# A change to a kernel

A Trainium2 kernel in raw Bass. Each change is traced through the code before it is run; then its result is given, and at the end why.

## The inputs

From the reference program:

~~~python
kernel_name = 'mk_perceiver_d1_seqx_r4_2daf17'
~~~

The reference program's inputs, by name, type and shape:

~~~text
x: float32 [64, 32, 256]
ctx_1024: float32 [64, 257, 256]
L0_xattn_Wq: float32 [256, 256]
L0_xattn_bq: float32 [256]
L0_xattn_Wk: float32 [256, 256]
L0_xattn_bk: float32 [256]
L0_xattn_Wv: float32 [256, 256]
L0_xattn_bv: float32 [256]
L0_xattn_Wr: float32 [256, 256]
L0_xattn_br: float32 [256]
L0_attn_W_q: float32 [32, 256]
L0_attn_W_k: float32 [32, 256]
L0_attn_gain: float32 [256]
L0_attn_bias: float32 [256]
L0_attn_log_mix: float32 []
L0_attn_log_scale: float32 []
L0_ffn_Wr: float32 [256, 8]
L0_ffn_W1: float32 [8, 256, 1024]
L0_ffn_b1: float32 [8, 1024]
L0_ffn_W2: float32 [8, 1024, 256]
L0_ffn_b2: float32 [8, 256]
~~~

## The kernel

This version passes the check below. Parts that the changes do not touch are left out, as marked.

~~~python
from contextlib import ExitStack
import numpy as np
import concourse.bass as bass
from concourse import mybir
F32 = mybir.dt.float32
BF16 = mybir.dt.bfloat16
I32 = mybir.dt.int32
ALU = mybir.AluOpType
ACT = mybir.ActivationFunctionType
AX = mybir.AxisListType
B, T, D, C = 64, 32, 256, 257
P = 128
DC = D // P
TOK = B * T
NG = TOK // P
# ... lines 16 to 18 left out
E, F = 8, 1024
FC = F // P
H = 32
NBLK = TOK // P + E - 1
# ... lines 23 to 34 stand in the diff
ROUND = float(3 << 22)
# ... lines 36 to 41 left out
def at_least(eng, sem, count):
    if not isinstance(count, int) or count > 0:
        eng.wait_ge(sem, count)
# ... lines 45 to 48 left out
def upto(value, most):
    return min(value, most) if isinstance(value, int) else value
def groups(k, parity, behind):
    g = 2 * k + parity - behind
# ... lines 53 to 61 stand in the diff
    for s in range(PEELED):
        step(s // 2, s % 2, s // 4, s // 2 % 2)
    with eng.Fori(0, (NG - 2 - PEELED) // 4) as i:
        for k, half, kp in ((3 + 2 * i, 1 + i, 1), (4 + 2 * i, 2 + i, 0)):
# ... lines 66 to 77 left out
def following(j, q, turn):
    return j + 1, (q + 1) % SLOTS, turn + (q + 1) // SLOTS
def perceiver_layer(nc, a, out):
    ctx = ExitStack()
    with ctx:
# ... lines 83 to 110 left out
        tri = sb("tri", [P, P], BF16)
        ones = sb("ones", [P, P], BF16)
# ... lines 113 to 174 left out
        attT = sb("attT", [P, P])
# ... lines 176 to 182 left out
        onehot = sb("onehot", [P, 2, E], BF16)
        so_far = sb("so_far", [P, 3, E], BF16)
        place = sb("place", [P, 4], I32)
# ... lines 186 to 192 left out
        index = sb("index", [P, E])
        base_w = sb("base_w", [P, E], BF16)
        one8 = sb("one8", [P, E])
        LATE = WAVES[-1][1]
        blk_i = sb("blk_i", [P, LATE], I32)
        blk, blk_rows = sb("blk", [P, LATE]), sb("blk_rows", [P, LATE])
        count_e, used_e, m_e, c_e, ends, starts, from_e, took = (
            sb(n, [P, E]) for n in ("count_e", "used_e", "m_e", "c_e", "ends", "starts", "from_e", "took"))
        past, chosen, picked = (sb(n, [P, LATE, E]) for n in ("past", "chosen", "picked"))
        expert, row_f = (sb(n, [P, LATE]) for n in ("expert", "row_f"))
# ... lines 203 to 216 left out
        p_msg = b5[:, 0:D]
# ... lines 218 to 224 left out
        p_rank = b7[:, D:D + 2 * E]
        p_count = b7[:, D + 2 * E:D + 3 * E]
# ... lines 227 to 242 left out
        S = {n: sem(n) for n in names}
# ... lines 244 to 246 left out
        f_row_ld = [sem(f"f_row_ld{q}") for q in range(SLOTS)]
# ... lines 248 to 262 left out
        def group_of(t, g):
# ... lines 264 to 281 stand in the diff
            def made(ins):
# ... lines 283 to 285 left out
            def keep(t, pattern, base, mult, cmp, fill):
                made(pool.affine_select(t, t, pattern, cmp, fill, base=base, channel_multiplier=mult))
# ... lines 288 to 340 left out
            def scatter(q, r0, turn):
                s = r0 // 2
                count = in_register(pool, 16 + 32 * turn)
                settle(pool, S["consts"])
                pool.wait_ge(tokens_st[s], count)
                pool.tensor_copy(token_now[:, r0:r0 + 2], token_all[:, bass.ds(2 * q, 2)]).then_inc(S["token_r"], 1)
                count = in_register(pool, q + 1)
                settle(pool, S["consts"])
                pool.wait_ge(S["place_r"], count)
                pool.wait_ge(S["token_r"], count)
                pool.wait_ge(tokens_st[1 - s], 16)
                for i in range(2):
                    pool.indirect_dma_start(by_expert, bass.IndirectOffsetOnAxis(ap=place[:, r0 + i:r0 + i + 1], axis=0),
                                            token_now[:, r0 + i:r0 + i + 1], None).then_inc(tokens_st[s], 16)
# ... lines 355 to 358 left out
                pool.tensor_copy(so_far[:, 0, :], so_far[:, 2, :]).then_inc(S["count_r"], 1)
                settle(pool, S["consts"])
                pool.wait_ge(S["count_r"], 3 * q + 1)
                pool.tensor_tensor(so_far[:, 1, :], so_far[:, 0, :], onehot[:, 0, :], ALU.add).then_inc(S["count_r"], 1)
                pool.wait_ge(S["count_r"], 3 * q + 2)
                pool.tensor_tensor(so_far[:, 2, :], so_far[:, 1, :], onehot[:, 1, :], ALU.add).then_inc(S["count_r"], 1)
            def gather(j):
                at_least(pool, f_y_st[j % 2], 16 * (j // 2 - 1))
                pool.wait_ge(token_ld[j % SLOTS], 16 * (j // SLOTS + 1))
                w = max(w for w in range(len(WAVES)) if FIRSTS[w] <= j)
                rows = by_token if w == len(WAVES) - 1 else by_token[0:WAVES[w][0] * P, :]
                pool.indirect_dma_start(f_row[:, j % SLOTS, :], None, rows,
                                        bass.IndirectOffsetOnAxis(ap=token_i[:, j:j + 1], axis=0)
                                        ).then_inc(f_row_ld[j % SLOTS], 16)
            def store(j):
                pool.wait_ge(S["f_y_cp"], j + 1)
                pool.indirect_dma_start(out_v, bass.IndirectOffsetOnAxis(ap=token_i[:, j:j + 1], axis=0),
                                        f_out[:, j % 2, :], None, bounds_check=TOK - 1, oob_is_err=False
# ... lines 377 to 389 stand in the diff
                        pool.wait_ge(S["khat_last_r"], 1)
                    settle(pool, S["consts"])
                    at_least(pool, S["scoresA"], g - 1)
                    pool.tensor_copy(khat[b][:, :, :, CF], khat_last[:, :, bass.ds(g * BG, BG)]
# ... lines 394 to 399 stand in the diff
                    settle(pool, S["consts"])
# ... lines 401 to 404 left out
                if one:
# ... lines 406 to 410 left out
# ... lines 411 to 419 stand in the diff
                if two:
# ... lines 421 to 423 left out
# ... lines 424 to 441 stand in the diff
                store(j - 3)
            for j in range(NBLK - 3, NBLK):
                store(j)
            pool.wait_ge(f_y_st[0], 16 * ((NBLK + 1) // 2))
            pool.wait_ge(f_y_st[1], 16 * (NBLK // 2))
        @block.sync
        def _(sp):
# ... lines 449 to 467 left out
            def load_w2(e):
                sp.dma_start(W2[:, bass.ds(e, 1)].rearrange("p e c d -> p (e c) d"),
                             a["L0_ffn_W2"][bass.ds(e, 1)].rearrange("e (c p) d -> p (e c) d", p=P)
                             ).then_inc(S["w2_ld"], 16)
# ... lines 472 to 479 left out
            def keep(q, r0):
                sp.wait_ge(S["prob_r"], q + 1)
                for i in range(2):
                    sp.dma_start(by_token[bass.ds((2 * q + i) * P, P), :], rows_out[:, r0 + i, :]
                                 ).then_inc(rows_st[r0 // 2], 16)
            for g in range(2, PEELED):
                next_group(g, g % 2)
                if g % 2:
                    load_w2(g // 2 - 1)
            with sp.Fori(0, (NG - 2 - PEELED) // 4) as i:
# ... lines 490 to 502 stand in the diff
                sp.dma_start(W1[q],
                             a["L0_ffn_W1"][bass.ds(e, 1)].rearrange("e (c p) f -> p (e c) f", p=P)
                             ).then_inc(w1_ld[q], 16)
            def load_tokens(w, j0, j1):
                pairs = WAVES[w][0] // 2
                sp.wait_ge(S["row_r"], w + 1)
                for i in range(2):
                    sp.wait_ge(tokens_st[i], 16 + 32 * ((pairs + 1 - i) // 2))
                    sp.wait_ge(rows_st[i], 16 + 32 * ((pairs + 1 - i) // 2))
                for j in range(j0, j1):
                    at_least(sp, token_ld[j % SLOTS], 16 * (j // SLOTS))
                    r = sp.value_load(row_i[0:1, j:j + 1], min_val=0, max_val=(E + 1) * TOK - P)
                    sp.dma_start(token_i[:, j:j + 1], by_expert[bass.ds(r, P), :]).then_inc(token_ld[j % SLOTS], 16)
            load_tokens(0, 0, FIRSTS[1])
            sp.wait_ge(S["pv"], NG - 1)
            stream_w1(0, 0, 0)
# ... lines 519 to 542 stand in the diff
# ... lines 543 to 548 left out
            def normal(g, dst, mv, rs, rs_r, done):
                v.wait_ge(S[rs_r], g + 1)
                v.tensor_scalar(dst, group_of(X, g), mv[:, 0:1], rs[:, 0:1], ALU.subtract, ALU.mult
                                ).then_inc(S[done], 1)
# ... lines 553 to 629 left out
                v.tensor_tensor(onehot[:], first_w[:], per_group(w_max[:]), ALU.is_equal).then_inc(S["onehot_r"], 1)
            def probability(q, r0):
                v.wait_ge(S["exp_r"], q + 1)
                v.tensor_reduce(e_sum[:], e_exp[:], AX.X, ALU.add).then_inc(S["sum_r"], 1)
                v.wait_ge(S["sum_r"], q + 1)
                v.reciprocal(rows_out[:, r0:r0 + 2, 2 * D:2 * D + 1], e_sum[:].rearrange("p (r o) -> p r o", o=1)
                             ).then_inc(S["prob_r"], 1)
            def places(q, r0, turn):
# ... lines 638 to 646 left out
                v.wait_ge(tokens_st[r0 // 2], 16 + 32 * turn)
                v.scalar_tensor_tensor(place[:, r0:r0 + 2], w_max[:], float(TOK), place_f[:], ALU.mult, ALU.add
                                       ).then_inc(S["place_r"], 1)
            planned = [0]
            def then(ins):
# ... lines 652 to 676 stand in the diff
                if not last:
                    then(v.tensor_scalar(took[:], ends[:], float(n), None, ALU.min))
                    then(v.tensor_scalar(starts[:], starts[:], float(n), None, ALU.min))
                    then(v.tensor_tensor(took[:], took[:], starts[:], ALU.subtract))
                    then(v.tensor_tensor(used_e[:], used_e[:], took[:], ALU.add))
# ... lines 682 to 688 stand in the diff
            def bias2(j, q, turn):
                e = expert_of(j)
                v.wait_ge(f_row_ld[q], 16 * (turn + 1))
                if isinstance(j, int) and j == 0:
                    v.wait_ge(S["b2_ld"], 16)
                v.scalar_tensor_tensor(f_row[:, q, D:2 * D], b2_all[:, bass.ds(e, 1), :].rearrange("p o d -> p (o d)"),
                                       f_row[:, q, 2 * D:2 * D + 1], f_row[:, q, D:2 * D], ALU.mult, ALU.add
                                       ).then_inc(S["f_b2_r"], 1)
            def in_T(j, q, turn):
                v.wait_ge(S["f_inT_tr"], j + 1)
                at_least(v, S["f_h_mm"], 2 * (j - 1))
                v.tensor_copy(f_inT[:, q % 2, :], p_in).then_inc(S["f_inT_cp"], 1)
            def result(j, q, turn):
                settle(v, S["consts"])
                v.wait_ge(S["f_b2_r"], j + 1)
                v.wait_ge(S["f_y_mm"], j + 1)
# ... lines 705 to 733 stand in the diff
# ... lines 734 to 738 left out
                if now:
# ... lines 740 to 742 left out
# ... lines 743 to 749 stand in the diff
                    v.wait_ge(S["ymsg_r"], g + 1)
# ... lines 751 to 756 stand in the diff
                    v.tensor_reduce(nmaxA[:], p_score, AX.X, ALU.max, negate=True).then_inc(S["nmaxA_r"], 1)
                if two:
                    g, b, _ = two
# ... lines 760 to 766 stand in the diff
# ... lines 767 to 769 left out
                if three:
# ... lines 771 to 773 left out
                    v.tensor_scalar(att[:], expB[:], rsumB[:, 0:1], 0.0, ALU.mult, ALU.max).then_inc(S["att_r"], 1)
                if coming:
                    moments(coming[0], st1, mv1, "st1_r", "mv1_r")
                if one:
# ... lines 778 to 785 stand in the diff
                    g, b, _ = four
                    v.wait_ge(S["gelu_r"], g + 1)
                    v.wait_ge(rows_st[kp], 16 + 32 * (half - 1))
                    if isinstance(g, int) and g == 0:
                        v.wait_ge(rows_st[1 - kp], 16)
# ... lines 791 to 796 left out
                if one:
                    g, b, _ = one
                    v.wait_ge(S["pT_tr"], g + 1)
                    at_least(v, S["pv"], g)
# ... lines 801 to 806 stand in the diff
# ... lines 807 to 832 left out
                if three:
# ... lines 834 to 836 left out
                    v.transpose(attT[:], att[:]).then_inc(S["attT_cp"], 1)
                if one:
                    g, b, _ = one
                    v.wait_ge(S["pv"], g + 1)
# ... lines 841 to 848 stand in the diff
# ... lines 849 to 851 left out
                    v.copy_predicated(scoreB[:, b, :], pick[:], p_scoreB).then_inc(S["selected"], 1)
                if four:
                    g, b, _ = four
                    v.wait_ge(S["rs3_r"], g + 1)
                    v.tensor_scalar(row(r4, 0, D), row(r4, D, 2 * D), mv3[:, 0:1], rs3[:, 0:1], ALU.subtract, ALU.mult
                                    ).then_inc(S["xn3_r"], 1)
                if two:
                    g, b, _ = two
# ... lines 860 to 871 stand in the diff
                    whole(now[0], 3)
                    fraction(now[0], 3)
                if three:
                    g, b, _ = three
                    v.wait_ge(S["msg_mm"], g + 1)
                    v.tensor_tensor(y_msg[:], p_msg, gain_msg[:], ALU.mult).then_inc(S["ymsg_r"], 1)
                if one:
                    g, b, _ = one
# ... lines 880 to 897 stand in the diff
                    bias1(*following(j, q, turn))
# ... lines 899 to 905 stand in the diff
# ... lines 906 to 937 left out
            def sine(g, b, u):
                half, r = u // 2, u % 2
# ... lines 940 to 944 left out
            def gelus(j, q, i):
                b = q % 2
                if i == 0:
                    at_least(act, S["f_y_mm"], j - 1)
                    act.wait_ge(S["f_b1_r"], j + 1)
                act.wait_ge(S["f_h_mm"], 2 * j + i + 1)
                for n in range(4 * i, 4 * i + 4):
# ... lines 952 to 965 stand in the diff
                    g, b, _ = three
# ... lines 967 to 970 left out
                if one:
# ... lines 972 to 975 left out
# ... lines 976 to 986 stand in the diff
# ... lines 987 to 990 left out
                if two:
# ... lines 992 to 994 left out
# ... lines 995 to 1001 stand in the diff
                if two:
                    g, b, _ = two
                    act.wait_ge(S["qk_mm"], g + 1)
# ... lines 1005 to 1012 stand in the diff
                    ctx_T_copy(g, 1)
                    sine(g, b, 1)
                    if isinstance(g, int) and g == 0:
# ... lines 1016 to 1028 left out
                if now:
# ... lines 1030 to 1043 stand in the diff
            def transposed(dst, src, done=None):
                k = src.shape[0]
                ins = pe.transpose(dst, src, ident[0:k, 0:k])
                if done:
                    ins.then_inc(S[done], 1)
# ... lines 1049 to 1055 left out
            for dc in range(DC):
                for ec in range(DC):
                    mm = pe.matmul(pK[0][:, dc * D:(dc + 1) * D], WkT[:, ec, dc * P:(dc + 1) * P], Wr[:, ec, :],
# ... lines 1059 to 1075 left out
            for r in range(DC):
                for c in range(DC):
                    mm = pe.matmul(b6[:, r * B:(r + 1) * B], Wkr[:, c, r * P:(r + 1) * P], last_T[:, c, :],
# ... lines 1079 to 1090 left out
            def ctx_project(g, half, r):
                pe.wait_ge(S["ctxT0_cp"], 2 * g + half + 1)
                pe.wait_ge(S["ctxT1_cp"], 2 * g + half + 1)
                at_least(pe, S["turns_r"], 4 * g + 2 * half + r - 1)
                for c in range(DC):
                    mm = pe.matmul(pK[r][:], Wkr[:, c, r * P:(r + 1) * P],
# ... lines 1097 to 1102 stand in the diff
                    transposed(p_in[:, c * P:(c + 1) * P], f_row[:, q, c * P:(c + 1) * P],
                               "f_inT_tr" if c == DC - 1 else None)
            def up(j, q, turn, i):
                if i == 0:
                    pe.wait_ge(S["f_inT_cp"], j + 1)
                    pe.wait_ge(w1_ld[q], 16 * (turn + 1))
                at_least(pe, S["f_gelu"], 2 * (j - 1) + i + 1)
                for n in range(4 * i, 4 * i + 4):
                    for c in range(DC):
                        mm = pe.matmul(pT[i][:, (n % 4) * P:(n % 4 + 1) * P], W1[q][:, c, n * P:(n + 1) * P],
                                       f_inT[:, q % 2, c * P:(c + 1) * P], start=c == 0, stop=c == DC - 1)
                mm.then_inc(S["f_h_mm"], 1)
            def down(j, q, parts):
                e = pe.value_load(expert_i[0:1, bass.ds(j, 1)], min_val=0, max_val=E - 1)
                if isinstance(j, int) and j == 0:
                    pe.wait_ge(S["w2_ld"], 16 * E)
                    pe.wait_ge(S["turns_r"], 4 * NG)
                at_least(pe, S["f_y_cp"], j)
                for i in parts:
                    pe.wait_ge(S["f_gelu"], 2 * j + i + 1)
                    for n in range(4 * i, 4 * i + 4):
                        mm = pe.matmul(p_out, f_hT[q % 2][:, n * P:(n + 1) * P],
                                       W2[:, bass.ds(e, 1), n, :].rearrange("p o d -> p (o d)"),
# ... lines 1126 to 1152 stand in the diff
                    pe.wait_ge(S["xn_r"], g + 1)
                    at_least(pe, S["selected"], g - 2)
# ... lines 1155 to 1158 left out
                if one:
# ... lines 1160 to 1164 left out
                    for r in range(DC):
                        for j in range(BG):
                            mm = pe.matmul(p_score[j * T:(j + 1) * T, :], qT[:, r, j * T:(j + 1) * T],
# ... lines 1168 to 1174 stand in the diff
                    g, b, _ = two
                    pe.wait_ge(S["h_r"], g + 1)
                    pe.wait_ge(S["x1_r"], g + 1)
# ... lines 1178 to 1183 stand in the diff
                    g, b, _ = one
                    pe.wait_ge(S["probsA"], g + 1)
# ... lines 1186 to 1192 stand in the diff
                    at_least(pe, S["xnT_cp"], upto(g + 3, NG))
                    at_least(pe, S["ymsg_r"], g - 1)
                    for c in range(DC):
                        mm = pe.matmul(p_sim, hT[:, c, :], hT[:, c, :], start=c == 0, stop=c == DC - 1)
                    mm.then_inc(S["sim_mm"], 1)
# ... lines 1198 to 1203 stand in the diff
                if one:
                    g, b, _ = one
# ... lines 1206 to 1213 stand in the diff
                        for j in range(BG):
                            mm = pe.matmul(p_o[j * T:(j + 1) * T, :], probsT[:, c, j * T:(j + 1) * T],
# ... lines 1216 to 1228 stand in the diff
                        pe.wait_ge(S["w_ld"], 16 * W_LOADS)
# ... lines 1230 to 1232 left out
                    for r in range(DC):
                        for c in range(DC):
                            mm = pe.matmul(p_q[:, r * P:(r + 1) * P], Wq[:, c, r * P:(r + 1) * P], xnT[:, c, :],
                                           start=c == 0, stop=c == DC - 1)
                    mm.then_inc(S["qproj"], 1)
# ... lines 1238 to 1246 left out
                if four:
                    g, b, _ = four
# ... lines 1249 to 1264 stand in the diff
                    at_least(pe, S["q_r"], upto(2 * g + 4, 2 * NG))
                    at_least(pe, S["qk_cp"], 2 * g)
# ... lines 1267 to 1294 stand in the diff
                up(j, q, turn, 1)
# ... lines 1296 to 1302 stand in the diff
        "L0_attn_log_mix", "L0_attn_log_scale", "L0_ffn_Wr", "L0_ffn_W1", "L0_ffn_b1", "L0_ffn_W2", "L0_ffn_b2"]
# ... lines 1304 to 1320 left out
~~~

## The check

Each version is built for the chip and then run in the instruction-level simulator with its race detector on. The run must end, and the outputs must be finite and agree with the reference within bounds. A version can fail by a data race, a semaphore race, a deadlock, NaN or inf, wrong values, a read of memory that it has not written, or a refusal by the build. The simulator fills memory that was never written with NaN and refuses most reads of bytes that still belong to an earlier tile. The race detector takes semaphore waits and drains, with what follows from them, as order. Queue order serves between TensorE's matmuls and transposes, except in the row-tile case below; on another engine it does not order a compute instruction's write after an earlier compute instruction's read, whatever the distance. It also counts as data races, when nothing orders them, two engines on one PSUM bank and 32-partition quadrant, reads included; two matmuls from different row tiles of one tiling mode into one bank and quadrant; and two Pool instructions in which different Q7 cores both read or both write the same 16 partitions, the cores being counted from each operand's start partition. A wait on an engine's compute instruction covers its earlier compute instructions. Most reads of SBUF or PSUM bytes last written under another tensor's name are refused, padding included.

## Change 1, to the kernel above

~~~diff
--- before.py
+++ after.py
@@ -23,12 +23,9 @@
 TOP = 8
 SLOTS = 4
 ROW = 2 * D + 1
-WAVES = ((10, 3), (14, 4), (NG, 16))
+WAVES = ((10, 3), (12, 2), (14, 2), (NG, 16))
 EARLY = sum(n for _, n in WAVES[:-1])
 FIRSTS = [sum(n for _, n in WAVES[:w]) for w in range(len(WAVES))]
-FILL = {(16, "b2"): 1, (16, "c"): 1, (16, "d"): 1, (16, "e"): 1, (17, "a"): 2, (17, "c"): 1, (17, "d"): 1,
-        (18, "a"): 2, (19, "a"): 2, (19, "e"): 1, (20, "e"): 15}
-FIRST_AT = {(16, "b"): 0, (19, "e"): 1}
 EPS = 1e-5
 INV_2PI = float(1.0 / (2.0 * np.pi))
 TWO_PI = 6.283185
@@ -53,9 +50,9 @@
     if isinstance(g, int) and not 0 <= g < NG:
         return None
     return g, (parity - behind) % 2, k + (parity - behind) // 2
-def pair(k, parity, kp):
+def pair(k, kp):
     q = k - 3
-    if parity or isinstance(q, int) and not 0 <= q < NG // 2:
+    if isinstance(q, int) and not 0 <= q < NG // 2:
         return None
     return q, 2 * ((kp + 1) % 2)
 def run_steps(eng, step):
@@ -264,18 +261,8 @@
             return t[:, bass.ds(g, 1), :].rearrange("p o d -> p (o d)")
         def row(r, lo, hi):
             return rows_out[:, r, lo:hi]
-        def filler(quarter, first):
-            done = [0]
-            def fill(k, parity, place):
-                if not isinstance(k, int):
-                    return
-                at = (2 * k + parity, place)
-                if at in FIRST_AT:
-                    first(FIRSTS[FIRST_AT[at]])
-                for _ in range(FILL.get(at, 0)):
-                    quarter(done[0] // 4, done[0] % 4)
-                    done[0] += 1
-            return fill
+        def ring(j):
+            return j, j % SLOTS, j // SLOTS
         @block.gpsimd
         def _(pool):
             n = [0]
@@ -377,13 +364,11 @@
                                         ).then_inc(f_y_st[j % 2], 16)
             def step(k, parity, half, kp):
                 now, one, two, three, four, coming = (groups(k, parity, n) for n in (0, 1, 2, 3, 4, -1))
-                routed, s = pair(k, parity, kp), 2 * k + parity
-                if parity and pair(k, 0, kp):
-                    q, r0 = pair(k, 0, kp)
-                    scatter(q, r0, half - 2 + kp)
-                if isinstance(k, int) and s == 19:
-                    for j in range(FIRSTS[1], FIRSTS[1] + 3):
-                        gather(j)
+                routed, s = pair(k, kp), 2 * k + parity if isinstance(k, int) else None
+                if s in (17, 19):
+                    scatter(*routed, half - 2 + kp)
+                if s == 18:
+                    gather(4)
                 if now:
                     g, b, _ = now
                     if isinstance(g, int) and g == 0:
@@ -394,6 +379,8 @@
                                      ).then_inc(S["klast_r"], 1)
                 if two:
                     rstd(two[0], mv2, ve2, rs2, "mv2_r", "ve2_r", "rs2_r")
+                if s == 16:
+                    gather(1)
                 if two:
                     g, b, _ = two
                     count = in_register(pool, g - 1)
@@ -411,9 +398,11 @@
                     pool.wait_ge(S["rsumA_r"], counts[0])
                     pool.tensor_scalar(o_norm[:], ctx_last[:, b, :], probs[:, CF:C], rsumA[:, 0:1], ALU.mult, ALU.mult
                                        ).then_inc(S["last_r"], 1)
+                if s == 16:
+                    gather(2)
                 if four:
                     rstd(four[0], mv3, ve3, rs3, "mv3_r", "ve3_r", "rs3_r")
-                if routed:
+                if routed and not parity:
                     count_pair(routed[0])
                 if coming:
                     add_bv(coming[0])
@@ -424,18 +413,24 @@
                     pool.tensor_tensor(hg[:, b, :], h[:, b, :], gain_self[:], ALU.mult).then_inc(S["hg_m"], 1)
                     pool.wait_ge(S["hg_m"], g + 1)
                     pool.tensor_tensor(hg[:, b, :], hg[:, b, :], gbias[:], ALU.add).then_inc(S["hg_r"], 1)
-                if isinstance(k, int) and s == 0:
+                if s == 0:
                     late_constants()
-                if isinstance(k, int) and s == 15:
-                    for j in range(FIRSTS[1]):
-                        gather(j)
-                if isinstance(k, int) and s in (16, 17):
-                    store(s - 16)
-                if isinstance(k, int) and s == 19:
+                if routed and parity and s not in (17, 19):
+                    scatter(*routed, half - 2 + kp)
+                if s == 15:
+                    gather(0)
+                if s == 17:
+                    store(0)
+                    gather(3)
+                if s == 18:
+                    store(1)
+                if s == 19:
                     store(2)
-                    gather(FIRSTS[1] + 3)
+                    gather(5)
+                    gather(6)
+                if s == 20:
+                    scatter(*routed, half - 2 + kp)
             run_steps(pool, step)
-            scatter(NG // 2 - 1, (NG - 2) % 4, NG // 4 - 1)
             store(3)
             for j in range(EARLY, NBLK):
                 gather(j)
@@ -490,13 +485,13 @@
                 for k, r0 in ((3 + 2 * i, 0), (4 + 2 * i, 2)):
                     next_group(2 * k, 0)
                     next_group(2 * k + 1, 1)
+                    load_w2(k - 1)
                     keep(k - 3, r0)
-                    load_w2(k - 1)
             next_group(NG - 2, 0)
+            load_w2(NG // 2 - 2)
             next_group(NG - 1, 1)
+            load_w2(NG // 2 - 1)
             keep(4, 0)
-            load_w2(NG // 2 - 2)
-            load_w2(NG // 2 - 1)
             def stream_w1(j, q, turn):
                 at_least(sp, S["f_h_mm"], 2 * (j - SLOTS + 1))
                 e = sp.value_load(expert_i[0:1, bass.ds(j, 1)], min_val=0, max_val=E - 1)
@@ -519,24 +514,25 @@
             sp.wait_ge(S["scoresA"], NG - 1)
             sp.dma_start(b2_all.rearrange("p e d -> p (e d)"),
                          a["L0_ffn_b2"].rearrange("e d -> (e d)").partition_broadcast(P)).then_inc(S["b2_ld"], 16)
-            sp.wait_ge(f_row_ld[0], 16)
             sp.wait_ge(S["kproj"], 4 * NG)
             stream_w1(1, 1, 0)
             sp.wait_ge(S["khat_r"], 4 * NG)
             stream_w1(2, 2, 0)
             keep(5, 2)
+            load_tokens(1, 3, 5)
+            sp.wait_ge(S["pv"], NG)
+            stream_w1(*ring(3))
+            stream_w1(*ring(4))
             keep(6, 0)
-            load_tokens(1, FIRSTS[1], FIRSTS[2])
-            sp.wait_ge(S["pv"], NG)
-            for j in range(FIRSTS[1], EARLY):
-                stream_w1(j, j % SLOTS, j // SLOTS)
-                if j == SLOTS:
-                    keep(7, 2)
-            load_tokens(2, EARLY, EARLY + SLOTS)
+            load_tokens(2, 5, 7)
+            stream_w1(*ring(5))
+            stream_w1(*ring(6))
+            keep(7, 2)
+            load_tokens(3, EARLY, EARLY + SLOTS)
             for j in range(EARLY, NBLK):
-                stream_w1(j, j % SLOTS, j // SLOTS)
+                stream_w1(*ring(j))
                 if (j - EARLY) % SLOTS == 0 and j + SLOTS < NBLK:
-                    load_tokens(2, j + SLOTS, j + 2 * SLOTS)
+                    load_tokens(3, j + SLOTS, min(j + 2 * SLOTS, NBLK))
         @block.vector
         def _(v):
             def stats(g, st, st_r):
@@ -652,25 +648,27 @@
                 planned[0] += 1
                 ins.then_inc(S["plan"], 1)
                 v.wait_ge(S["plan"], planned[0])
-            def plan(w):
+            def per_block(t, n):
+                return t.rearrange("p (n o) -> p n o", o=1).to_broadcast([P, n, E])
+            def per_expert(t, n):
+                return t.rearrange("p (o e) -> p o e", o=1).to_broadcast([P, n, E])
+            def plan_experts(w):
                 n, j0, last = WAVES[w][1], FIRSTS[w], w == len(WAVES) - 1
-                def per_block(t):
-                    return t.rearrange("p (n o) -> p n o", o=1).to_broadcast([P, n, E])
-                def per_expert(t):
-                    return t.rearrange("p (o e) -> p o e", o=1).to_broadcast([P, n, E])
                 v.wait_ge(S["count_cp"], w + 1)
                 then(v.scalar_tensor_tensor(m_e[:], count_e[:], 1.0 / P, used_e[:], ALU.mult, ALU.subtract))
                 then(v.tensor_scalar(c_e[:], m_e[:], (63.5 if last else -63.5) / P, ROUND, ALU.add, ALU.add))
                 then(v.tensor_scalar(c_e[:], c_e[:], ROUND, None, ALU.subtract))
                 then(v.tensor_tensor_scan(ends[:], one8[:], c_e[:], 0.0, ALU.mult, ALU.add))
-                then(v.tensor_tensor(past[:, 0:n, :], per_block(blk[:, 0:n]), per_expert(ends[:]), ALU.is_ge))
+                then(v.tensor_tensor(past[:, 0:n, :], per_block(blk[:, 0:n], n), per_expert(ends[:], n), ALU.is_ge))
                 then(v.tensor_reduce(expert[:, 0:n], past[:, 0:n, :], AX.X, ALU.add))
                 v.tensor_scalar(expert_i[:, j0:j0 + n], expert[:, 0:n], float(E - 1), None, ALU.min
                                 ).then_inc(S["expert_r"], 1)
+            def plan_rows(w):
+                n, j0, last = WAVES[w][1], FIRSTS[w], w == len(WAVES) - 1
                 then(v.tensor_tensor(starts[:], ends[:], c_e[:], ALU.subtract))
                 then(v.tensor_tensor(from_e[:], used_e[:], starts[:], ALU.subtract))
-                then(v.tensor_tensor(chosen[:, 0:n, :], per_block(expert[:, 0:n]), per_expert(index[:]), ALU.is_equal))
-                then(v.tensor_tensor(picked[:, 0:n, :], chosen[:, 0:n, :], per_expert(from_e[:]), ALU.mult))
+                then(v.tensor_tensor(chosen[:, 0:n, :], per_block(expert[:, 0:n], n), per_expert(index[:], n), ALU.is_equal))
+                then(v.tensor_tensor(picked[:, 0:n, :], chosen[:, 0:n, :], per_expert(from_e[:], n), ALU.mult))
                 then(v.tensor_reduce(row_f[:, 0:n], picked[:, 0:n, :], AX.X, ALU.add))
                 v.scalar_tensor_tensor(row_i[:, j0:j0 + n], row_f[:, 0:n], float(P), blk_rows[:, 0:n],
                                        ALU.mult, ALU.add).then_inc(S["row_r"], 1)
@@ -682,7 +680,11 @@
             def expert_of(j):
                 return v.value_load(expert_i[0:1, bass.ds(j, 1)], min_val=0, max_val=E - 1)
             def bias1(j, q, turn):
+                if isinstance(j, int) and j in FIRSTS:
+                    v.wait_ge(S["expert_r"], FIRSTS.index(j) + 1)
                 e = expert_of(j)
+                if isinstance(j, int) and j == 0:
+                    v.wait_ge(S["b1_cp"], 1)
                 at_least(v, S["f_gelu"], 2 * (j - 1))
                 v.tensor_copy(b1_now[:, q % 2, :], b1_T[:, bass.ds(e, 1), :].rearrange("p o n -> p (o n)")
                               ).then_inc(S["f_b1_r"], 1)
@@ -705,29 +707,16 @@
                 at_least(v, f_y_st[q % 2], 16 * (2 * turn + q // 2))
                 v.scalar_tensor_tensor(f_out[:, q % 2, :], p_out, f_row[:, q, 2 * D:2 * D + 1], f_row[:, q, D:2 * D],
                                        ALU.mult, ALU.add).then_inc(S["f_y_cp"], 1)
-            def first(j):
-                v.wait_ge(S["expert_r"], FIRSTS.index(j) + 1)
-                if j == 0:
-                    v.wait_ge(S["b1_cp"], 1)
-                bias1(j, j % SLOTS, j // SLOTS)
-                in_T(j, j % SLOTS, j // SLOTS)
-            def quarter(j, i):
-                at = j, j % SLOTS, j // SLOTS
-                if i == 2:
-                    if j + 1 not in FIRSTS:
-                        bias1(*following(*at))
-                        in_T(*following(*at))
-                    bias2(*at)
-                if i == 3:
-                    result(*at)
-            fill = filler(quarter, first)
+            def begin(j):
+                bias1(*ring(j))
+                in_T(*ring(j))
+            def end(j):
+                bias2(*ring(j))
+                result(*ring(j))
             def step(k, parity, half, kp):
                 now, one, two, three, four, coming = (groups(k, parity, n) for n in (0, 1, 2, 3, 4, -1))
-                routed, s = pair(k, parity, kp), 2 * k + parity
+                routed, s = pair(k, kp), 2 * k + parity if isinstance(k, int) else None
                 r4 = (2 * kp + parity) % 4
-                fill(k, parity, "a")
-                if isinstance(k, int) and s == 19:
-                    plan(1)
                 if now:
                     ctx_T_copy(now[0], 0)
                 if two:
@@ -743,7 +732,7 @@
                     v.tensor_copy(xnT[:].rearrange("p c n -> p (c n)"), p_xnT).then_inc(S["xnT_cp"], 1)
                 if two:
                     moments(two[0], st2, mv2, "st2_r", "mv2_r")
-                if routed:
+                if s == 20:
                     route(routed[0])
                 if four:
                     g, b, _ = four
@@ -751,6 +740,12 @@
                     v.wait_ge(S["hg_r"], g + 1)
                     at_least(v, S["gelu_r"], g)
                     v.tensor_tensor(y[:], y_msg[:], hg[:, b, :], ALU.add).then_inc(S["y_r"], 1)
+                if s == 16:
+                    begin(0)
+                if s == 18:
+                    route(routed[0])
+                if s == 19:
+                    plan_experts(2)
                 if one:
                     g, b, _ = one
                     v.wait_ge(S["scoresA"], g + 1)
@@ -760,7 +755,8 @@
                     at_least(v, S["msg_mm"], g - 1)
                     at_least(v, S["hg_m"], g - 1)
                     normal(g, h[:, b, :], mv2, rs2, "rs2_r", "h_r")
-                fill(k, parity, "b")
+                if s == 17:
+                    end(0)
                 if three:
                     g, b, _ = three
                     v.wait_ge(S["probsB"], g + 1)
@@ -778,8 +774,18 @@
                     g, b, _ = one
                     v.wait_ge(S["probsA"], g + 1)
                     v.reciprocal(rsumA[:], sumA[:]).then_inc(S["rsumA_r"], 1)
-                if isinstance(k, int) and s == 15:
-                    plan(0)
+                if s == 17:
+                    plan_experts(1)
+                if s == 18:
+                    end(1)
+                if routed and not parity and (s is None or s < 18):
+                    route(routed[0])
+                if routed and parity and s != 19:
+                    probability(*routed)
+                if routed and parity and s not in (17, 19):
+                    places(*routed, half - 2 + kp)
+                if s == 15:
+                    plan_experts(0)
                 if coming:
                     normal_x(coming[0], coming[1])
                 if four:
@@ -801,6 +807,8 @@
                     v.tensor_copy(probsT[:].rearrange("p c n -> p (c n)"), p_pT).then_inc(S["pT_cp"], 1)
                 if four:
                     moments(four[0], st3, mv3, "st3_r", "mv3_r")
+                if s == 19:
+                    plan_rows(2)
                 if two:
                     g, b, _ = two
                     if isinstance(g, int) and g == 0:
@@ -841,8 +849,8 @@
                     v.wait_ge(S["last_r"], g + 1)
                     v.scalar_tensor_tensor(o_norm[:], p_o, rsumA[:, 0:1], o_norm[:], ALU.mult, ALU.add
                                            ).then_inc(S["o_r"], 1)
-                fill(k, parity, "b2")
-                fill(k, parity, "c")
+                if s == 17:
+                    plan_rows(1)
                 if two:
                     g, b, _ = two
                     settle(v, S["consts"])
@@ -860,12 +868,18 @@
                     v.wait_ge(S["selected"], g + 1)
                     v.tensor_reduce(nmaxB[:, b:b + 1], scoreB[:, b, :], AX.X, ALU.max, negate=True
                                     ).then_inc(S["nmaxB_r"], 1)
-                fill(k, parity, "d")
                 if one:
                     g, b, _ = one
                     v.wait_ge(S["oT_tr"], g + 1)
                     at_least(v, S["aproj"], g)
                     v.tensor_copy(o_T[:].rearrange("p c n -> p (c n)"), p_oT).then_inc(S["oT_cp"], 1)
+                if s == 15:
+                    plan_rows(0)
+                if s == 16:
+                    begin(1)
+                if s == 19:
+                    end(2)
+                    begin(4)
                 if now:
                     whole(now[0], 2)
                     fraction(now[0], 2)
@@ -880,18 +894,25 @@
                     v.wait_ge(S["aproj"], g + 1)
                     v.wait_ge(S["xb_r"], g + 1)
                     v.tensor_tensor(group_of(X, g), p_a, group_of(X, g), ALU.add).then_inc(S["x1_r"], 1)
+                if s == 17:
+                    begin(2)
+                if s == 18:
+                    begin(3)
                 if four:
                     g, b, _ = four
-                    if routed:
+                    if s in (16, 18):
                         v.wait_ge(S["rank_mm"], routed[0] + 1)
                     v.wait_ge(S["route_mm"], g + 1)
                     v.tensor_copy(logits[:, b, :], p_route).then_inc(S["logits_r"], 1)
-                if routed:
+                if s == 20:
+                    end(3)
+                if s in (18, 20):
                     probability(*routed)
+                if s in (16, 18, 20):
                     places(*routed, half - 2 + kp)
-                if isinstance(k, int) and s == 20:
-                    plan(2)
-                fill(k, parity, "e")
+                if s == 20:
+                    plan_experts(3)
+                    plan_rows(3)
             run_steps(v, step)
             def late_block(j, q, turn):
                 if not isinstance(j, int) or j + 1 < NBLK:
@@ -899,7 +920,9 @@
                     in_T(*following(j, q, turn))
                 bias2(j, q, turn)
                 result(j, q, turn)
-            first(EARLY)
+            for j in range(4, EARLY):
+                begin(j + 1)
+                end(j)
             run_late(v, late_block)
         @block.scalar
         def _(act):
@@ -952,14 +975,9 @@
                     ins = act.activation(f_hT[b][:, n * P:(n + 1) * P], pT[i][:, (n % 4) * P:(n % 4 + 1) * P],
                                          ACT.Gelu, bias=b1_now[:, b, n:n + 1])
                 ins.then_inc(S["f_gelu"], 1)
-            def quarter(j, i):
-                if i < 2:
-                    gelus(j, j % SLOTS, i)
-            fill = filler(quarter, lambda j: None)
             def step(k, parity, half, kp):
                 now, one, two, three, four = (groups(k, parity, n) for n in (0, 1, 2, 3, 4))
-                routed, s = pair(k, parity, kp), 2 * k + parity
-                fill(k, parity, "a")
+                routed, s = pair(k, kp), 2 * k + parity if isinstance(k, int) else None
                 if now:
                     ctx_T_copy(now[0], 0)
                 if three:
@@ -976,11 +994,10 @@
                     at_least(act, S["rsumA_r"], g)
                     act.activation(probs[:], p_score, ACT.Exp, bias=nmaxA[:, 0:1], accum_out=sumA[:]
                                    ).then_inc(S["probsA"], 1)
-                if routed:
+                if routed and (parity and s != 19 or s in (18, 20)):
                     q, _ = routed
                     act.wait_ge(S["below_r"], q + 1)
                     act.activation(e_exp[:], below[:], ACT.Exp).then_inc(S["exp_r"], 1)
-                fill(k, parity, "b")
                 def gelu_y():
                     g, b, _ = four
                     act.wait_ge(S["y_r"], g + 1)
@@ -995,7 +1012,8 @@
                     act.copy(hT[:].rearrange("p c n -> p (c n)"), p_hT).then_inc(S["hT_cp"], 1)
                 if four and not now:
                     gelu_y()
-                fill(k, parity, "b2")
+                if s in (16, 17, 18, 19):
+                    gelus(s - 16, s % SLOTS, 0)
                 if now:
                     turn(now[0], 0)
                     turn(now[0], 1)
@@ -1005,8 +1023,8 @@
                     at_least(act, S["scoreB_mm"], g)
                     act.mul(qB[:], p_qk[0:H, :], float(H ** -0.5)).then_inc(S["qk_cp"], 1)
                     act.copy(kB[:], p_qk[H:2 * H, :]).then_inc(S["qk_cp"], 1)
-                fill(k, parity, "c")
-                fill(k, parity, "d")
+                if s in (16, 17, 18, 19):
+                    gelus(s - 16, s % SLOTS, 1)
                 if now:
                     g, b, _ = now
                     sine(g, b, 0)
@@ -1030,14 +1048,15 @@
                     g, b, _ = now
                     sine(g, b, 2)
                     sine(g, b, 3)
-                if isinstance(k, int) and s == 1:
+                if s == 1:
                     act.wait_ge(S["b1_tr"], 1)
                     act.copy(b1_T[:].rearrange("p e n -> p (e n)"), p_b1).then_inc(S["b1_cp"], 1)
-                fill(k, parity, "e")
             run_steps(act, step)
             def late_block(j, q, turn):
                 gelus(j, q, 0)
                 gelus(j, q, 1)
+            for j in range(4, EARLY):
+                late_block(*ring(j))
             run_late(act, late_block)
         @block.tensor
         def _(pe):
@@ -1097,6 +1116,10 @@
                                    ctx_T[:, c, half * 512:(half + 1) * 512], start=c == 0, stop=c == DC - 1)
                 mm.then_inc(S["kproj"], 1)
             def in_T(j, q, turn):
+                if isinstance(j, int) and j in FIRSTS:
+                    pe.wait_ge(S["expert_r"], FIRSTS.index(j) + 1)
+                if isinstance(j, int) and j == 0:
+                    pe.wait_ge(S["turns_r"], 4 * NG)
                 pe.wait_ge(f_row_ld[q], 16 * (turn + 1))
                 at_least(pe, S["f_inT_cp"], j)
                 for c in range(DC):
@@ -1126,27 +1149,38 @@
                                        start=n == 0, stop=n == FC - 1, skip_group_check=True)
                 if 1 in parts:
                     mm.then_inc(S["f_y_mm"], 1)
-            def first(j):
-                pe.wait_ge(S["expert_r"], FIRSTS.index(j) + 1)
-                if j == 0:
-                    pe.wait_ge(S["turns_r"], 4 * NG)
-                in_T(j, j % SLOTS, j // SLOTS)
-            def quarter(j, i):
-                at = j, j % SLOTS, j // SLOTS
-                if i < 2:
-                    up(*at, i)
-                if i == 2:
-                    if j + 1 not in FIRSTS:
-                        in_T(*following(*at))
-                    down(j, j % SLOTS, (0,))
-                if i == 3:
-                    down(j, j % SLOTS, (1,))
-            fill = filler(quarter, first)
+            def msg(three):
+                g, b, _ = three
+                pe.wait_ge(S["attT_cp"], g + 1)
+                at_least(pe, S["selected"], upto(g + 2, NG))
+                pe.matmul(p_msg, attT[:], h[:, b, :], start=True, stop=True).then_inc(S["msg_mm"], 1)
+            def rank(q):
+                pe.wait_ge(S["count_r"], 3 * q + 3)
+                pe.wait_ge(S["onehot_r"], q + 1)
+                pe.matmul(p_rank, tri[:], onehot[:].rearrange("p g e -> p (g e)"), start=True, stop=False,
+                          skip_group_check=True)
+                mm = pe.matmul(p_rank, ones[:], so_far[:, 0:2, :].rearrange("p g e -> p (g e)"),
+                               start=False, stop=True, skip_group_check=True)
+                if isinstance(q, int) and 2 * q + 2 in [n for n, _ in WAVES]:
+                    pe.matmul(p_count, ones[:], so_far[:, 2, :], start=True, stop=False, skip_group_check=True)
+                    mm = pe.matmul(p_count, ones[:], base_w[:], start=False, stop=True, skip_group_check=True)
+                mm.then_inc(S["rank_mm"], 1)
             def step(k, parity, half, kp):
                 now, one, two, three, four = (groups(k, parity, n) for n in (0, 1, 2, 3, 4))
-                routed, s = pair(k, parity, kp), 2 * k + parity
+                routed, s = pair(k, kp), 2 * k + parity if isinstance(k, int) else None
                 r4 = (2 * kp + parity) % 4
-                fill(k, parity, "a")
+                if s in (17, 18, 19, 20):
+                    down(s - 17, (s - 17) % SLOTS, (1,))
+                if s in (18, 19, 20):
+                    up(*ring(s - 16), 0)
+                if s == 20:
+                    pe.wait_ge(S["logits_r"], NG)
+                    rank(routed[0])
+                    up(*ring(4), 1)
+                if s == 18:
+                    msg(three)
+                if s in (18, 19):
+                    up(*ring(s - 16), 1)
                 if now:
                     g, b, q = now
                     ctx_transposes(g, b, q, 0)
@@ -1168,7 +1202,9 @@
                                            khat[b][:, r, j, :], start=r == 0, stop=r == DC - 1,
                                            skip_group_check=True)
                     mm.then_inc(S["scoresA"], 1)
-                fill(k, parity, "b")
+                if routed and parity and s not in (17, 19):
+                    pe.wait_ge(S["logits_r"], 2 * k - 3)
+                    rank(routed[0])
                 if now:
                     ctx_project(now[0], 0, 0)
                 if two:
@@ -1178,6 +1214,10 @@
                     for c in range(DC):
                         transposed(p_hT[:, c * P:(c + 1) * P], h[:, b, c * P:(c + 1) * P],
                                    "hT_tr" if c == DC - 1 else None)
+                if s == 16:
+                    in_T(*ring(0))
+                if s in (16, 17):
+                    up(*ring(s - 16), 0)
                 if now:
                     ctx_project(now[0], 0, 1)
                 if one:
@@ -1186,7 +1226,6 @@
                     for c in range(CC):
                         transposed(p_pT[:, c * P:(c + 1) * P], probs[:, c * P:(c + 1) * P],
                                    "pT_tr" if c == CC - 1 else None)
-                fill(k, parity, "b2")
                 if two:
                     g, b, _ = two
                     pe.wait_ge(S["hT_cp"], g + 1)
@@ -1198,6 +1237,8 @@
                     for c in range(DC):
                         mm = pe.matmul(p_qk, WqkT[:, c, :], hT[:, c, :], start=c == 0, stop=c == DC - 1)
                     mm.then_inc(S["qk_mm"], 1)
+                if s in (16, 17):
+                    up(*ring(s - 16), 1)
                 if now:
                     g, b, q = now
                     ctx_transposes(g, b, q, 1)
@@ -1206,8 +1247,8 @@
                     pe.wait_ge(S["pT_cp"], g + 1)
                     at_least(pe, S["o_r"], g)
                     at_least(pe, S["logits_r"], g - 3)
-                    if parity and pair(k, 0, kp):
-                        pe.wait_ge(S["place_r"], k - 2)
+                    if parity and routed:
+                        pe.wait_ge(S["place_r"], routed[0] + 1)
                     if isinstance(g, int) and g == 1:
                         pe.wait_ge(S["b1_cp"], 1)
                     for c in range(CC):
@@ -1216,13 +1257,14 @@
                                            ctx_rows[b][:, j, c, :], start=c == 0, stop=c == CC - 1,
                                            skip_group_check=True)
                     mm.then_inc(S["pv"], 1)
-                fill(k, parity, "c")
                 if two:
                     g, b, _ = two
                     pe.wait_ge(S["qk_cp"], 2 * g + 2)
                     pe.wait_ge(S["simm_r"], g + 1)
                     pe.matmul(p_scoreB, qB[:], kB[:], start=True, stop=True).then_inc(S["scoreB_mm"], 1)
-                fill(k, parity, "d")
+                if s in (16, 17):
+                    down(s - 16, (s - 16) % SLOTS, (0,))
+                    in_T(*ring(s - 15))
                 if now:
                     g, b, _ = now
                     if isinstance(g, int) and g == 0:
@@ -1249,16 +1291,13 @@
                     pe.wait_ge(S["xn3_r"], g + 1)
                     at_least(pe, S["o_r"], upto(g + 4, NG))
                     at_least(pe, S["logits_r"], g)
-                    if parity and pair(k, 0, kp):
-                        pe.wait_ge(S["place_r"], k - 2)
+                    if parity and routed:
+                        pe.wait_ge(S["place_r"], routed[0] if s == 19 else routed[0] + 1)
                     for c in range(DC):
                         transposed(p_xn3T[:, c * P:(c + 1) * P], row(r4, c * P, (c + 1) * P),
                                    "xn3T_tr" if c == DC - 1 else None)
-                if three:
-                    g, b, _ = three
-                    pe.wait_ge(S["attT_cp"], g + 1)
-                    at_least(pe, S["selected"], upto(g + 2, NG))
-                    pe.matmul(p_msg, attT[:], h[:, b, :], start=True, stop=True).then_inc(S["msg_mm"], 1)
+                if three and s != 18:
+                    msg(three)
                 if one:
                     g, b, _ = one
                     pe.wait_ge(S["oT_cp"], g + 1)
@@ -1267,28 +1306,20 @@
                     for c in range(DC):
                         mm = pe.matmul(p_a, o_T[:, c, :], Wv[:, c, :], start=c == 0, stop=c == DC - 1)
                     mm.then_inc(S["aproj"], 1)
+                if s in (18, 19):
+                    down(s - 16, (s - 16) % SLOTS, (0,))
+                    in_T(*ring(s - 15))
                 if four:
                     g, b, _ = four
                     pe.wait_ge(S["xn3T_cp"], g + 1)
                     for c in range(DC):
                         mm = pe.matmul(p_route, xn3T[:, c, :], Wroute[:, c, :], start=c == 0, stop=c == DC - 1)
                     mm.then_inc(S["route_mm"], 1)
-                if routed:
-                    q, _ = routed
-                    pe.wait_ge(S["count_r"], 3 * q + 3)
-                    pe.wait_ge(S["onehot_r"], q + 1)
-                    pe.matmul(p_rank, tri[:], onehot[:].rearrange("p g e -> p (g e)"), start=True, stop=False,
-                              skip_group_check=True)
-                    mm = pe.matmul(p_rank, ones[:], so_far[:, 0:2, :].rearrange("p g e -> p (g e)"),
-                                   start=False, stop=True, skip_group_check=True)
-                    if isinstance(q, int) and 2 * q + 2 in [n for n, _ in WAVES]:
-                        pe.matmul(p_count, ones[:], so_far[:, 2, :], start=True, stop=False, skip_group_check=True)
-                        mm = pe.matmul(p_count, ones[:], base_w[:], start=False, stop=True, skip_group_check=True)
-                    mm.then_inc(S["rank_mm"], 1)
-                if isinstance(k, int) and s == 1:
+                if s in (16, 18):
+                    rank(routed[0])
+                if s == 1:
                     pe.wait_ge(S["b1_ld"], 16)
                     transposed(p_b1, b1_rows[:], "b1_tr")
-                fill(k, parity, "e")
             run_steps(pe, step)
             def late_block(j, q, turn):
                 up(j, q, turn, 0)
@@ -1296,7 +1327,13 @@
                 if not isinstance(j, int) or j + 1 < NBLK:
                     in_T(*following(j, q, turn))
                 down(j, q, (0, 1))
-            first(EARLY)
+            for j in range(4, EARLY):
+                if j > 4:
+                    up(*ring(j), 0)
+                    up(*ring(j), 1)
+                down(j, j % SLOTS, (0,))
+                in_T(*ring(j + 1))
+                down(j, j % SLOTS, (1,))
             run_late(pe, late_block)
 _INS = ["x", "ctx_1024", "L0_xattn_Wq", "L0_xattn_bq", "L0_xattn_Wk", "L0_xattn_bk", "L0_xattn_Wv", "L0_xattn_bv",
         "L0_xattn_Wr", "L0_xattn_br", "L0_attn_W_q", "L0_attn_W_k", "L0_attn_gain", "L0_attn_bias",
~~~

### Trace

1. The diff, hunk by hunk.
- Constants: WAVES becomes (10,3),(12,2),(14,2),(16,16), FILL and FIRST_AT go, `pair` drops parity, and `ring(j)` replaces `filler`.
- Pool: scatter, gather and store are placed by step number s (scatter at 17, 19 and 20 moved; gathers 0 to 6 spread over steps 15 to 19).
- SP: order of `load_w2`/`keep`, four waves of `load_tokens`, `stream_w1(*ring(j))`; the `f_row_ld[0]` wait is removed.
- Vector: `plan` splits into `plan_experts`/`plan_rows`; `bias1` takes over the `expert_r` and `b1_cp` waits; `begin`/`end` replace `first`/`quarter`; `route`, `probability` and `places` get new places.
- Scalar: `gelus` at steps 16 to 19, exp mostly on odd steps, two late blocks.
- TensorE: `in_T` takes the `expert_r` and `turns_r` waits; `rank` and `msg` become functions and move; `up`/`down`/`in_T` at steps 16 to 20; weaker `place_r` wait at step 19; late blocks 4 to 6.

2. WAVES. EARLY = 3+2+2 = 7 and FIRSTS = [0, 3, 5, 7], as before EARLY = 3+4 = 7. NBLK = 16+8-1 = 23, so the last wave covers 7 to 22, which is 16 blocks. In `load_tokens(3, j+4, min(j+8, 23))`, j = 7, 11, 15 give 11..14, 15..18 and 19..22. The counts fit.

3. Is each pair q = k-3 handled once? Places: odd steps other than 17 and 19 give q = 0..4 (k = 3..7), then steps 16, 18 and 20 give q = 5, 6, 7. Probability: odd steps to 17 give q = 0..5, then 18 and 20 give 6 and 7. Rank: odd steps to 15 give 0..4, then 16, 18, 20. Scatter: odd steps to 19 give 0..6, then 20 gives 7 with turn 5-2+0 = 3 and r0 = 2, equal to the removed `scatter(NG // 2 - 1, (NG - 2) % 4, NG // 4 - 1)`. Each pair occurs exactly once per engine.

4. Does `rank` on an odd step share bank 7 with a read in flight? It waits `logits_r` >= 2k-3. At step 2k `four` is g = 2k-4, whose logits copy brings `logits_r` to 2k-3, so that copy is covered. The p_o read of step 2k was waited for by the xn3T transposes (`o_r` >= g+4 = 2k). After rank, `pv` waits `place_r` >= k-2 = q+1, which comes after the reader `places`. No collision in these lines.

5. Step 19 waits only `place_r` >= routed[0] = 6, while places(6) of step 18 raises it to 7. Can the xn3T write meet the vector read of p_rank? The same transposes wait `xn3_r` >= 16, and that increment is on a vector instruction of step 19, later in vector's program than places(6). A wait on an engine's compute instruction covers its earlier compute instructions under the stated check, so the weaker count is harmless.

6. Block 0 at step 16, k = 8, parity 0. The groups: now = 16, out of range, None; one = 15; two = 14; three = 13; four = 12. The vector order as the hunks give it: y for `four` ending in `.then_inc(S["y_r"], 1)`; then `if s == 16: begin(0)`; then `one`'s `v.wait_ge(S["scoresA"], g + 1)` and nmaxA; then `two`'s `normal(g, h[:, b, :], mv2, rs2, "rs2_r", "h_r")`.

7. What does `begin(0)` need? `bias1(0, 0, 0)` waits `expert_r` >= 1 (plan_experts(0), step 15) and `b1_cp` >= 1 (step 1), both earlier; `f_gelu` has the non-positive count -2 and is skipped. Then vector's `in_T` runs `v.wait_ge(S["f_inT_tr"], j + 1)`, hence `f_inT_tr` >= 1. Its producer is TensorE's `in_T`: `"f_inT_tr" if c == DC - 1 else None`. No earlier block exists, so the semaphore is 0 until TensorE's in_T(0).

8. Where is TensorE's in_T(0)? At step 16 the leading `down`/`up` blocks are for 17 and later. scoresA for group 15 goes first. Then `if two:` has `pe.wait_ge(S["h_r"], g + 1)` with g = 14, that is `h_r` >= 15, and `x1_r` >= 15, followed by the `p_hT` transposes. Only after them stands `if s == 16: in_T(*ring(0))`.

9. Could `h_r` be 15 already? `normal` increments it once per group by `S[done]`. Group g is normalised at step g+2: step 15 handles group 13 and leaves `h_r` at 14. Group 14 is handled at step 16, after `begin(0)` in vector's stream. So TensorE stands at `h_r` >= 15 with the value 14, and vector stands at `f_inT_tr` >= 1 with the value 0.

10. Can either queue go round its wait? The Trainium skill's PSUM page states that the VectorE queue is strict FIFO, so normal h cannot pass the wait inside begin(0). The Trainium skill's TensorE page allows only LDWEIGHTS to be pulled ahead; matmuls, transposes among them, keep program order. So in_T(0) cannot pass the hT transposes, which stand behind the `h_r` wait. The removed version had `(16, "b"): 0` with vector's fill "b" after normal h and TensorE's fill "b" before `if two:`; the change reverses both positions, which closes the cycle.

11. Do the inputs of in_T(0) or a special case open it? Pool's gather(0) at the end of step 15 supplies `f_row_ld[0]`, and `turns_r` reaches 64 at step 15, but both waits come after the blocked one. Scalar's step 16 cannot raise `h_r` or `f_inT_tr`. No printed line raises either semaphore from another engine.

12. Remaining places, briefly. Step 17 on vector has `end(0)` after normal h, and steps 18 and 19 have begin(3) and begin(4) late in the step; they lie beyond the block. The removed `sp.wait_ge(f_row_ld[0], 16)` affects only when SP streams W1. Bank assignments of p_in and p_out are left out, and nothing here rests on them.

13. Forecast: the cycle at step 16 is met on every schedule, since it uses only two in-order queues and fixed counts. The earlier places traced (`rank`, `place_r`, wave counts) showed no prior fault. The version should stop in a deadlock, with VectorE waiting on `f_inT_tr` and TensorE on `h_r`.

Verdict before the run: it deadlocks (chance of passing: 3 in 100).

### Result

The version deadlocked.

~~~text
DeadlockException: Deadlock detected!
simulate(): machine quiescent with 8 timeline(s) still parked — deadlock:
  Core 0: DVE waits for PE, PE waits for DVE.
  The program has branches, so an instruction said to be still to come may never run.
  Core 0: DVE is stuck at I-3535 (TensorCopy, kernel.py:702): f_inT_tr (Sem222) is 0 and must be >= 1. PE I-7050 (Matmult, kernel.py:1065) would add 1, but comes 5 instructions after I-7043, where PE is stuck; 14 more instructions would add to it.
  Core 0: PE is stuck at I-7043 (EventSemaphore, just before kernel.py:1065): h_r (Sem168) is 14 and must be >= 15. DVE I-3541 (TensorScalarPtr, kernel.py:547) would add 1, but comes 3 instructions after I-3535, where DVE is stuck; 1 more instruction would add to it.
  Core 0: SP is stuck at I-1431 (DMACopy, kernel.py:478): prob_r (Sem211) is 5 and must be >= 6. DVE I-3698 (Reciprocal, kernel.py:631) would add 1, but comes 83 instructions after I-3535, where DVE is stuck; 2 more instructions would add to it.
  Core 0: PL is stuck at I-692 (TensorScalarPtr, kernel.py:399): rsumA_r (Sem154) is 15 and must be >= 16. DVE I-3548 (Reciprocal, kernel.py:776) would add 1, but comes 7 instructions after I-3535, where DVE is stuck.
  Core 0: ACT is stuck at I-5308 (EventSemaphore, just before kernel.py:995): nmaxA_r (Sem152) is 15 and must be >= 16. DVE I-3537 (TensorReduce, kernel.py:752) would add 1, but comes 1 instruction after I-3535, where DVE is stuck.
~~~

## Trying a fix

Steps 6 to 9 found this cycle: DVE at I-3535 wants `f_inT_tr` 1, which PE I-7050 would give behind I-7043, where PE wants `h_r` 15 from DVE I-3541. The transposes of block 0 must precede the `p_hT` transposes, where the removed "b" fill had them; `begin(0)` can then stay.

~~~diff
--- before.py
+++ after.py
@@ -1208,4 +1208,6 @@
                 if now:
                     ctx_project(now[0], 0, 0)
+                if s == 16:
+                    in_T(*ring(0))
                 if two:
                     g, b, _ = two
@@ -1215,6 +1217,4 @@
                         transposed(p_hT[:, c * P:(c + 1) * P], h[:, b, c * P:(c + 1) * P],
                                    "hT_tr" if c == DC - 1 else None)
-                if s == 16:
-                    in_T(*ring(0))
                 if s in (16, 17):
                     up(*ring(s - 16), 0)
~~~

TensorE reaches `in_T(0)` after `scoresA` of group 15 with no wait on `h_r`. Its inputs come from step 15, so VectorE passes `begin(0)` and normalises group 14. The TensorE position is the one that the passing version used, which speaks against a new bank collision. The later `begin`, `end`, `up` and `down` waits trace without a cycle. The remaining risk is a race in steps 16 to 20 or the late blocks, hidden so far by the deadlock. Chance of passing: 84 in 100.

The patched version passed the check.

The run confirms the cure at step 16, and that no further fault shows; the patched version was not run on a chip. The try's "must precede the `p_hT` transposes" is too strong: by the printed order, moving `begin(0)` behind `normal` would also break this cycle. The patch gives up the change's TensorE place for `in_T(*ring(0))`: group 14's `p_hT` transposes now queue behind block 0's and their `f_row_ld[0]` wait.

## Why change 1 failed

The deciding rule is the one the skill pages give: VectorE's queue is strict FIFO, and TensorE pulls only LDWEIGHTS ahead, so neither queue can pass its wait. In the kernel before the change, TensorE's `fill(k, parity, "b")` stood before the `h_r` wait and vector's stood after `normal`. A chip would hang too, as each of the two queues waits for an increment that stands behind the other's wait (not run).

The trace in hindsight. The forecast was right, and steps 6 to 10 decided it.

Step 1 is false where it gives Scalar "two late blocks": `range(4, EARLY)` with EARLY = 7 is blocks 4, 5 and 6, three. Nothing later used that count. Step 1 is also false where it says that the scatters at 17 and 19 moved: they still stand at the head of their steps, while those of the other odd steps moved to the step's end and the last one moved into step 20. Step 12 is too narrow where it says that the removed `sp.wait_ge(f_row_ld[0], 16)` affects only when SP streams W1: `keep(5, 2)` and the later `load_tokens` calls stood behind it too. None of these bears on the forecast.

The patched version keeps vector's `begin(0)` ahead of `normal` and passes, so that position alone is harmless; step 10 rightly names both reversals. It also bears out step 11: the inputs of `in_T(0)` arrive without help from anything behind the blocked waits. No step named a second fault, and the run showed none.

To carry over. When a change moves work within two engines' unrolled steps, list each wait that moved or whose producer moved, with its producer's position on the other engine. Check that no wait ahead of that producer needs something that now follows the listed wait, directly or through a third engine.
